# A change to a kernel

A Trainium2 kernel in raw Bass. Each change is traced through the code before it is run; then its result is given, and at the end why.

## The inputs

From the reference program:

~~~python
kernel_name = 'mk_gnn_ffn_d1_gnn_r8_29a998'
~~~

The reference program's inputs, by name, type and shape:

~~~text
x: float32 [6250, 512]
src: int32 [100000]
dst: int32 [100000]
edge_attr_20: float32 [100000, 20]
edge_attr_3: float32 [100000, 3]
edge_weight: float32 [100000]
L0_gnn_W_in2f_s: float32 [128, 128]
L0_gnn_W_in2f_v: float32 [128, 128]
L0_gnn_Wf1: float32 [20, 128]
L0_gnn_bf1: float32 [128]
L0_gnn_Wf2: float32 [128, 768]
L0_gnn_bf2: float32 [768]
L0_gnn_W1_s: float32 [256, 128]
L0_gnn_W1_v: float32 [256, 128]
L0_gnn_W2_s: float32 [128, 128]
L0_gnn_W2_v: float32 [128, 128]
L0_ffn_Wa: float32 [3, 160, 160]
L0_ffn_ba: float32 [3, 160]
L0_ffn_Ws: float32 [3, 160, 160]
L0_ffn_bs: float32 [3, 160]
~~~

## The kernel

This version passes the check below. Parts that the changes do not touch are left out, as marked.

~~~python
from contextlib import ExitStack
import numpy as np
import concourse.bass as bass
from concourse import mybir
F32 = mybir.dt.float32
BF16 = mybir.dt.bfloat16
F16 = mybir.dt.float16
I32 = mybir.dt.int32
ALU = mybir.AluOpType
ACT = mybir.ActivationFunctionType
AX = mybir.AxisListType
N = 6250
E = 100000
C = 128
D = 4 * C
NRBF = 20
P = 125
TPG = 4
GE = TPG * P
NG = E // GE
NT = N // P
WIN = 48
MAXP = (N + WIN - 1) // WIN
NP = N + WIN
# ... lines 25 to 32 left out
LOWS = 1 << LOW_BITS
HIGHS = ((N - 1) >> (BUCKET_BITS + LOW_BITS)) + 1
SRC, RCUT, UNIT, DST = C, C + 1, C + 2, C + 5
ROW = C + 6
class Steps:
    def __init__(self, sem, ahead=0):
        self.sem, self.ahead = sem, ahead
    def start(self, eng):
        if self.ahead:
            eng.sem_inc(self.sem, self.ahead)
    def wait(self, eng, step):
        eng.wait_ge(self.sem, step + 1 + self.ahead)
    def wait_apart(self, eng, step, passed):
        self.wait(eng, step)
        eng.sem_inc(passed, 1)
class Item:
    def __init__(self, g, it, slot, use, total):
        self.g, self.it, self.slot, self.use, self.total = g, it, slot, use, total
        self.first = isinstance(g, int) and g == 0
        self.fresh = isinstance(g, int) and g < 4
    def later(self, n):
        if isinstance(self.g, int) and self.g + n >= self.total:
# ... lines 55 to 60 stand in the diff
    for s in range(lead):
        body(item(k, 0, s, total))
    turns = (total - lead - reach) // 4
    with eng.Fori(0, turns) as i:
        for s in range(4):
            body(item(k, i, s + lead, total))
    for s in range(total - lead - 4 * turns):
        body(item(k, turns, s + lead, total))
def alloc(nc, ctx):
    def sb(name, shape, dt=F32):
        return ctx.enter_context(nc.sbuf_tensor(name, shape, dt))
    def ps(name, shape, dt=F32):
        return ctx.enter_context(nc.psum_tensor(name, shape, dt))
    def sem(name):
        return ctx.enter_context(nc.semaphore(name))
    return sb, ps, sem
def setup_and_nodes(nc, a, keep):
    with ExitStack() as ctx:
        sb, ps, sem = alloc(nc, ctx)
# ... lines 80 to 103 left out
        ident = keep["ident"]
# ... lines 105 to 108 left out
        s_w = sem("s_w")
# ... lines 110 to 134 left out
        def _(sp):
# ... lines 136 to 143 left out
            def load(tile):
                nxt = tile.later(4)
                if nxt:
                    normed.wait(sp, tile.it)
                    sp.dma_start(x_t[:, tile.slot, :], a["x"][bass.ds(nxt.g * P, P), :]).then_inc(s_x[tile.slot], 16)
            over(sp, 0, NT, 4, load)
        @block.gpsimd
        def _(pool):
            pool.memset(ident[:, :], 0.0).then_inc(s_id, 1)
# ... lines 153 to 155 left out
            pool.iota(keep["win_iota_int"][:, :], pattern=[[1, WIN]], base=0, channel_multiplier=0).then_inc(s_win, 1)
# ... lines 157 to 162 left out
            pool.iota(keep["row_iota_int"][:, :], pattern=[[1, C]], base=0, channel_multiplier=0).then_inc(s_win, 1)
            pool.iota(keep["part_iota_int"][:, :], pattern=[[0, 1]], base=0, channel_multiplier=1).then_inc(s_win, 1)
            pool.iota(keep["ends_iota_int"][:, :, :], pattern=[[GE - 1, 2], [GE, NG]], base=0, channel_multiplier=0).then_inc(s_win, 1)
# ... lines 166 to 180 left out
            pool.tensor_tensor(rsq[:, 0, :], rsq[:, 0, :], rsq[:, 1, :], ALU.add).then_inc(s_sq, 1)
            pool.wait_ge(s_sq, 2)
            pool.tensor_tensor(rsq[:, 0, :], rsq[:, 0, :], rsq[:, 2, :], ALU.add).then_inc(s_sq, 1)
            pool.wait_ge(s_ready, 32)
        @block.scalar
        def _(act):
            act.dma_start(wf2_raw[:, :], a["Wf2"][:, 0:D]).then_inc(s_w, 16)
            act.dma_start(bf2_raw[:, :], a["bf2"][:, 0:D].to_broadcast([P, D])).then_inc(s_w, 16)
            act.dma_start(w1_raw[:, 0:2, :], a["W1_s"].rearrange("(f h) c -> f h c", h=2)).then_inc(s_w, 16)
            act.dma_start(w1_raw[:, 2:4, :], a["W1_v"].rearrange("(f h) c -> f h c", h=2)).then_inc(s_w, 16)
            act.dma_start(w2_raw[:, 0, :], a["W2_s"]).then_inc(s_w, 16)
            act.dma_start(w2_raw[:, 1, :], a["W2_v"]).then_inc(s_w, 16)
            copied.start(act)
            for s in range(4):
                act.sem_inc(s_rows_out[s], 16)
            act.wait_ge(s_w_in, 32)
            nc.scalar.mul(w_in_s[:, :, :], w_in[:, :, :], RC).then_inc(s_setup, 1)
            act.wait_ge(s_w, 16 * 6)
# ... lines 199 to 204 left out
            def roots(tile):
                var.wait(act, tile.it)
                nc.scalar.activation(std[:, tile.slot:tile.slot + 1], mv[:, tile.slot, 1:2], ACT.Sqrt,
                                     bias=eps[:, 0:1]).then_inc(root.sem, 1)
            def body(tile):
# ... lines 210 to 214 left out
                act.dma_start(a["table"][bass.ds(tile.g * P, P), :], rows[:, tile.slot, :]).then_inc(s_rows_out[tile.slot], 16)
            def copy(tile):
                turned.wait(act, tile.it)
                projected.wait(act, tile.it - 4)
                nc.scalar.copy(xT[:, tile.slot, :, :], psT[tile.slot][:, :, :]).then_inc(copied.sem, 1)
# ... lines 220 to 228 left out
        def _(pe):
# ... lines 230 to 233 left out
            def turn(tile):
                normed.wait(pe, tile.it)
                copied.wait(pe, tile.it - 4)
                for b in range(4):
                    part = xn[:, tile.slot, 0:C] if b == 0 else xn[:, tile.slot, C + b - 1:C + b - 1 + 3 * C - 2:3]
                    last = nc.tensor.transpose(psT[tile.slot][:, b, :], part, ident[0:P, 0:P])
                last.then_inc(turned.sem, 1)
            def body(tile):
# ... lines 242 to 245 left out
                for b in range(4):
                    last = nc.tensor.matmul(psR[tile.slot][:, b, :], xT[:, tile.slot, b, :],
                                            w_in_s[:, min(b, 1), :], start=True, stop=True)
                last.then_inc(projected.sem, 1)
# ... lines 250 to 252 left out
        def _(dve):
            chain = [0]
            def link(ins):
                chain[0] += 1
                ins.then_inc(s_v, 1)
# ... lines 258 to 269 left out
            def moments(tile):
                dve.wait_ge(s_x[tile.slot], tile.use * 16 + 16)
# ... lines 272 to 282 left out
            def body(tile):
# ... lines 284 to 288 left out
                dve.wait_ge(s_rows_out[tile.slot], tile.use * 16 + 16)
# ... lines 290 to 306 left out
def count_edges(nc, a, keep):
    with ExitStack() as ctx:
        sb, ps, sem = alloc(nc, ctx)
# ... lines 310 to 348 left out
        def _(pe):
            counted.start(pe)
            def count(gr):
                hot_made.wait(pe, gr.it)
                stored.wait(pe, gr.it - 4)
                for t in range(TPG):
                    last = nc.tensor.matmul(ps_c[gr.slot][:, t * LOWS:(t + 1) * LOWS], high_hot[gr.slot][:, t, :],
                                            low4[gr.slot][:, t, :], start=True, stop=True)
                last.then_inc(counted.sem, 1)
# ... lines 358 to 364 left out
        def _(dve):
            chain = [0]
            def link(ins):
                chain[0] += 1
                ins.then_inc(s_v, 1)
# ... lines 370 to 394 left out
            nc.vector.tensor_reduce(row_total[:, :], total[:, :], AX.X, ALU.add).then_inc(s_row, 1)
# ... lines 396 to 400 left out
            for j in range(LOWS):
                ins = nc.vector.scalar_tensor_tensor(out=ended[:, :, :], in0=keep["ends_iota"][0:HIGHS, :, :], scalar=end[:, j:j + 1],
# ... lines 403 to 405 left out
            ins.then_inc(s_ended, 1)
# ... lines 407 to 414 left out
            nc.vector.tensor_scalar(keep["base"][:, :], ps_base[0:1, 0:NG], float(BUCKET), None, ALU.mult)
# ... lines 416 to 422 left out
def place_edges(nc, a, keep):
    with ExitStack() as ctx:
        sb, ps, sem = alloc(nc, ctx)
        fT = [sb(f"fT{s}", [NRBF + 1, GE]) for s in range(4)]
# ... lines 427 to 459 left out
        def _(sp):
            sp.wait_ge(s_ones, 1)
            def load(gr):
                spread_out.wait(sp, gr.it - 4)
                sp.dma_start(fT[gr.slot][0:NRBF, :], a["edge_attr_20"][:, bass.ds(gr.g * GE, GE)]).then_inc(s_f[gr.slot], 16)
# ... lines 465 to 476 left out
        def _(act):
            hidden_read.start(act)
            nc.scalar.preload_act_table_set("natural_log_exp_and_others")
            def body(gr):
# ... lines 481 to 484 left out
                if not gr.fresh:
                    act.wait_ge(s_out[gr.slot], gr.use * 64)
                nc.scalar.activation(rows[gr.slot][:, :, 0:C], ps_h[c][:, :, :], ACT.Relu).then_inc(hidden_read.sem, 1)
# ... lines 488 to 490 left out
                nc.scalar.activation(b[:, :, :], b[:, :, :], ACT.Ln, scale=0.5, bias=keep["half"][0:P, 0:1]).then_inc(log_made.sem, 1)
            over(act, 0, NG, 2, body, lead=4)
        @block.tensor
        def _(pe):
            spread_out.start(pe)
            looked.start(pe)
            def spread(gr):
                pe.wait_ge(s_f[gr.slot], gr.use * 16 + 16)
# ... lines 499 to 505 left out
                for i, out in enumerate((ps_key[gr.slot % 2], ps_high[gr.slot % 2])):
                    for t in range(TPG):
                        last = nc.tensor.matmul(out[:, t * P:(t + 1) * P], keys4[gr.slot][:, t, i:i + 1].to_broadcast([P, C]),
                                                keep["ident16"][0:P, 0:P], start=True, stop=True)
                last.then_inc(spread_out.sem, 1)
            def look_up(gr):
                high_made.wait(pe, gr.it)
                picked_made.wait(pe, gr.it - 1)
                for t in range(TPG):
                    last = nc.tensor.matmul(ps_look[:, t * LOWS:(t + 1) * LOWS], high_T[gr.slot % 2][:, t * P:(t + 1) * P],
                                            keep["places"][:, :, bass.ds(gr.g * TPG + t, 1)].rearrange("p l a -> p (l a)"),
                                            start=True, stop=True)
                last.then_inc(looked.sem, 1)
# ... lines 519 to 525 left out
        def _(dve):
            for st in (keys_made, high_made, ranked, picked_made, row_made):
                st.start(dve)
            for s in range(4):
                ins = nc.vector.memset(fT[s][:, :], 1.0)
            ins.then_inc(s_ones, 1)
            def keys(gr):
                spread_out.wait(dve, gr.it - 4)
                nc.vector.tensor_copy(keyf[gr.slot][:, :], keep["keys"][:, bass.ds(gr.g * TPG, TPG), 0]).then_inc(keyf_made.sem, 1)
                nc.vector.tensor_copy(keys4[gr.slot][:, :, :], keep["keys"][:, bass.ds(gr.g * TPG, TPG), :]).then_inc(keys_made.sem, 1)
            def from_psum(gr):
# ... lines 537 to 543 left out
                for t in range(TPG):
                    ins = nc.vector.scalar_tensor_tensor(out=same[c][:, t, :], in0=ps_key[c][0:P, t * P:(t + 1) * P],
                                                         scalar=keyf[gr.slot][:, t:t + 1], in1=keep["earlier"][0:P, 0:P],
                                                         op0=ALU.is_equal, op1=ALU.mult, accum_out=rank[c][:, t:t + 1])
                ins.then_inc(ranked.sem, 1)
            def to_row(gr):
                c = gr.slot % 2
                looked.wait(dve, gr.it)
                nc.vector.tensor_tensor(picked[c][:, :, :], ps_look[:, 0:TPG * LOWS].rearrange("p (t l) -> p t l", l=LOWS),
                                        keep["low_hot"][:, bass.ds(gr.g * TPG, TPG), :], ALU.mult).then_inc(picked_made.sem, 1)
                picked_made.wait(dve, gr.it)
                nc.vector.tensor_reduce(first_of[c][:, :], picked[c][:, :, :], AX.X, ALU.add).then_inc(first_made.sem, 1)
                log_made.wait(dve, gr.it)
                r = rows[gr.slot]
                nc.vector.tensor_tensor(r[:, :, 0:C], r[:, :, 0:C], size[c][:, :, :], ALU.add)
                nc.vector.tensor_copy(r[:, :, C:ROW], keep["edge"][:, bass.ds(gr.g * TPG, TPG), :])
                ranked.wait(dve, gr.it)
                first_made.wait(dve, gr.it)
                nc.vector.tensor_tensor(place[gr.slot][:, :], first_of[c][:, :], rank[c][:, :], ALU.add).then_inc(row_made.sem, 1)
            keys(item(0, 0, 0, NG))
            keys(item(0, 0, 1, NG))
            from_psum(item(0, 0, 0, NG))
# ... lines 566 to 572 left out
def sum_edges(nc, a, keep):
    with ExitStack() as ctx:
        sb, ps, sem = alloc(nc, ctx)
# ... lines 576 to 580 left out
        cut = [sb(f"cut{s}", [P, TPG, 4]) for s in range(2)]
        eq = sb("eq", [P, TPG, WIN])
        vu = sb("vu", [P, TPG, 3, C])
        dot2 = sb("dot2", [P, TPG, C])
        dot = [sb(f"dot{s}", [P, TPG, C]) for s in range(2)]
# ... lines 586 to 596 stand in the diff
        s_base = sem("s_base")
        s_zero = sem("s_zero")
        s_zero_v = sem("s_zero_v")
        h_turned = Steps(sem("h_turned"), 2)
        h_done = Steps(sem("h_done"), 2)
# ... lines 602 to 611 left out
        sum_made = Steps(sem("sum_made"), 16)
        sum_copied = Steps(sem("sum_copied"), 2)
        out_made = Steps(sem("out_made"), 2)
        added = Steps(sem("added"), 1)
        block = ctx.enter_context(nc.Block())
        def passes(eng):
            return eng.Fori(0, eng.value_load(keep["passes"][0:1, 0:1], min_val=1, max_val=MAXP))
        @block.sync
        def _(sp):
            by_group = a["sorted"].rearrange("(g p t) r -> p g (t r)", p=P, t=TPG)
            with passes(sp) as k:
                def load(gr):
                    sum_made.wait(sp, (gr.it - 4) * TPG + 3)
                    sp.dma_start(rows[gr.slot][:, :, :].rearrange("p t r -> p (t r)"),
                                 by_group[:, bass.ds(gr.g, 1), :].rearrange("p a r -> p (a r)")).then_inc(s_rows[gr.slot], 16)
                over(sp, k, NG, 3, load)
        @block.gpsimd
        def _(pool):
            nc.gpsimd.memset(keep["node_sums"][:, 2:4, :], 0.0).then_inc(s_zero, 1)
            pool.wait_ge(s_zero, 1)
            dot_made.start(pool)
            def wait(steps, step):
                steps.wait_apart(pool, step, s_gate)
            with passes(pool) as k:
                def gather(gr):
                    wait(msg_made, (gr.it - 4) * TPG + 3)
                    pool.wait_ge(s_rows[gr.slot], gr.use * 16 + 16)
                    pool.sem_inc(s_gate, 1)
                    pool.tensor_copy(dst4[gr.slot][:, :], rows[gr.slot][:, :, DST]).then_inc(dst_made.sem, 1)
                    wait(dst_made, gr.it)
                    for t in range(TPG):
                        pool.indirect_dma_start(got[gr.slot][:, t, :, :].rearrange("p b c -> p (b c)"), None, a["table"],
                                                bass.IndirectOffsetOnAxis(ap=dst4[gr.slot][:, t:t + 1], axis=0)
                                                ).then_inc(s_got[gr.slot], 16)
                def dots(gr):
                    wait(vu_made, gr.it)
                    wait(msg_made, (gr.it - 2) * TPG + 3)
                    pool.tensor_tensor(dot2[:, :, :], vu[:, :, 0, :], vu[:, :, 1, :], ALU.add).then_inc(dot_half.sem, 1)
                    wait(dot_half, gr.it)
                    pool.tensor_tensor(dot[gr.slot % 2][:, :, :], dot2[:, :, :], vu[:, :, 2, :], ALU.add).then_inc(dot_made.sem, 1)
                g0 = item(k, 0, 0, NG)
# ... lines 653 to 662 left out
        def _(act):
            vu_made.start(act)
            h_done.start(act)
            sum_copied.start(act)
            with passes(act) as k:
                def copy_hidden(gr):
                    h_turned.wait(act, gr.it)
                    w_made.wait(act, (gr.it - 2) * TPG + 3)
                    nc.scalar.copy(hT[gr.slot % 2][:, :], ps_h[:, 0:GE]).then_inc(h_done.sem, 1)
                def turn(gr):
                    act.wait_ge(s_got[gr.slot], gr.use * 64 + 64)
                    act.wait_ge(s_rows[gr.slot], gr.use * 16 + 16)
                    dot_made.wait(act, gr.it - 1)
                    for t in range(TPG):
                        for i in range(3):
# ... lines 678 to 687 stand in the diff
                def body(gr):
                    nxt = gr.later(1)
# ... lines 690 to 700 stand in the diff
            w_made.start(pe)
            sum_made.start(pe)
            out_made.start(pe)
            with passes(pe) as k:
                def hidden(gr):
                    pe.wait_ge(s_rows[gr.slot], gr.use * 16 + 16)
                    h_done.wait(pe, gr.it - 1)
                    for t in range(TPG):
                        last = nc.tensor.transpose(ps_h[:, t * P:(t + 1) * P], rows[gr.slot][:, t, 0:C], keep["ident"][0:P, 0:P])
                    last.then_inc(h_turned.sem, 1)
# ... lines 711 to 718 left out
                def add_up(slot, it, t):
                    msg_made.wait(pe, it * TPG + t)
                    if t == 0:
                        hot_made.wait(pe, it)
                        sum_copied.wait(pe, it - 2)
                    m, o, acc = msg[t], hot[slot % 2], ps_sum[slot % 2]
                    for b, cols, hots in ((0, slice(0, 1), slice(0, 1)), (1, slice(2, 5), slice(1, 4)),
                                          (2, slice(1, 2), slice(0, 1)), (3, slice(5, 6), slice(0, 1)),
                                          (4, slice(6, 7), slice(0, 1)), (5, slice(7, 8), slice(0, 1))):
                        last = nc.tensor.matmul(acc[:, cols, :].rearrange("p b w -> p (b w)"), m[:, b, :],
                                                o[:, t, hots, :].rearrange("p b w -> p (b w)"),
# ... lines 730 to 746 stand in the diff
                    for t in range(TPG):
                        weights(gr, t)
                        if t >= 2:
                            add_up(gr.slot, gr.it, t - 2)
                        elif not gr.first:
# ... lines 752 to 763 stand in the diff
                s.start(dve)
            nc.vector.memset(keep["node_sums"][:, 0:2, :], 0.0).then_inc(s_zero_v, 1)
            dve.wait_ge(s_zero_v, 1)
            dve.wait_ge(s_zero, 1)
            with passes(dve) as k:
                def numbers(gr):
                    dve.wait_ge(s_rows[gr.slot], gr.use * 16 + 16)
# ... lines 771 to 774 left out
                    nc.vector.tensor_tensor(col[c][:, :], r[:, :, SRC], keep["base_all"][:, bass.ds(gr.g, 1)].to_broadcast([P, TPG]),
                                            ALU.subtract).then_inc(num_made.sem, 1)
                def one_hots(gr):
                    num_made.wait(dve, gr.it)
                    nc.vector.tensor_tensor(eq[:, :, :], keep["win_iota"][:, :].unsqueeze(1).to_broadcast([P, TPG, WIN]),
                                            col[gr.slot % 2][:, :].unsqueeze(2).to_broadcast([P, TPG, WIN]),
                                            ALU.is_equal).then_inc(eq_made.sem, 1)
                def scale_hots(gr):
                    eq_made.wait(dve, gr.it)
                    sum_made.wait(dve, (gr.it - 2) * TPG + 3)
                    c = gr.slot % 2
                    nc.vector.tensor_tensor(hot[c][:, :, :, :], eq[:, :, :].unsqueeze(2).to_broadcast([P, TPG, 4, WIN]),
                                            cut[c][:, :, :].unsqueeze(3).to_broadcast([P, TPG, 4, WIN]),
                                            ALU.mult).then_inc(hot_made.sem, 1)
                def add_bias(gr, t):
                    w_made.wait(dve, gr.it * TPG + t)
                    msg_made.wait(dve, gr.it * TPG + t - 2)
                    nc.vector.tensor_tensor(wb[t % 2][:, :, :], ps_w[t][:, :, :], keep["bias"][:, :, :],
                                            ALU.add).then_inc(biased.sem, 1)
                def messages(gr, t):
                    if t == 0:
                        dve.wait_ge(s_got[gr.slot], gr.use * 64 + 64)
                        dot_made.wait(dve, gr.it)
                    biased.wait(dve, gr.it * TPG + t)
                    sum_made.wait(dve, (gr.it - 1) * TPG + t)
                    m, w, x = msg[t], wb[t % 2], got[gr.slot]
                    nc.vector.tensor_tensor(m[:, 0:2, :], w[:, 0:2, :], x[:, t, 0:1, :].to_broadcast([P, 2, C]), ALU.mult)
# ... lines 802 to 814 stand in the diff
                scale_hots(g0)
# ... lines 816 to 828 stand in the diff
                dve.wait_ge(s_base, k * 2 + 2)
NCH = 25
TPC = NT // NCH
NC_ = TPC * P
SOFT = 5 * NC_
# ... lines 834 to 840 left out
N_WEIGHTS = 36
NF = 5
def finish(nc, a, keep):
    with ExitStack() as ctx:
        sb, ps, sem = alloc(nc, ctx)
        x = sb("x", [P, 4, TPC, D])
        xl = sb("xl", [P, 4, TPC, D])
        st = [sb(f"st{s}", [C, 4, NC_]) for s in range(4)]
        soft = [sb(f"fsoft{s}", [C, SOFT]) for s in range(2)]
        stats = sb("fstats", [P, 4, TPC, 6])
        mv = sb("fmv", [P, 4, TPC, 2])
        std = sb("fstd", [P, 4, TPC])
        rstd = sb("frstd", [P, 4, TPC])
# ... lines 854 to 857 left out
        score = sb("score", [P, 2, TPC, 4, 16])
        best = sb("best", [P, 2, TPC, 4])
        any16 = sb("any16", [P, 2, TPC, 4])
        flags = sb("flags", [P, 2, TPC, 3])
        feats = sb("feats", [P, 2, TPC, 2, NF])
        mask = sb("mask", [P, 4, TPC, 4])
        fT = sb("ffT", [C, 2, 4 * P])
# ... lines 865 to 870 stand in the diff
        yr = sb("yr", [P, TPC, 2])
        yc = sb("yc", [P, TPC])
        hot = sb("fhot", [P, TPC, 2, 16])
        l1 = sb("l1", [C, 3, C])
        l2 = sb("l2", [C, 7, C])
        l3 = sb("l3", [C, 3, 4])
        b2 = sb("b2", [C, 3])
        ps_x = [ps(f"ps_x{t}", [P, 4, C]) for t in range(TPC)]
        ps_f = ps("ps_f", [C, 512])
        ps_l = [ps(f"ps_l{b}", [C, 512]) for b in range(4)]
        ps_y = ps("ps_y", [P, 512])
        y_ps = ps_y[:, 0:TPC * 2 * 4].rearrange("p (t q o) -> p t q o", q=2, o=4)
        s_zero = sem("f_zero")
        s_w = sem("f_w")
# ... lines 885 to 897 left out
        stat = Steps(sem("f_stat"))
        var = Steps(sem("f_var"))
        root = Steps(sem("f_root"))
        inv = Steps(sem("f_inv"))
        normed = Steps(sem("f_normed"))
# ... lines 903 to 910 stand in the diff
        done = Steps(sem("f_done"))
        dve_front = Steps(sem("dve_front"))
# ... lines 913 to 918 stand in the diff
        @block.sync
        def _(sp):
            for s in range(4):
                sp.dma_start(x[:, s, :, :], rows_of[s]).then_inc(s_x[s], 16)
            sp.wait_ge(s_zero, 1)
            wa, ws = a["Wa"], a["Ws"]
            weights = []
            for w, col in ((wa, (0, 0, C, 2, 0)), (ws, (1, 1, C, 2, HI))):
                first_block, _, _, rest_block, at = col
                for r, rows in ((0, slice(0, 2)), (2, slice(FLAG_IN, FLAG_IN + 2))):
                    weights.append((l1[r:r + 2, first_block, :], w[0, rows, 0:C]))
                    weights.append((l1[r:r + 2, rest_block, at:at + HI], w[0, rows, C:GE_DIM]))
            for m, bias in ((0, a["ba"]), (1, a["bs"])):
                weights.append((l1[4:5, m, :], bias[0:1, 0:C]))
                weights.append((l1[4:5, 2, m * HI:(m + 1) * HI], bias[0:1, C:GE_DIM]))
                weights.append((b2[:, m:m + 1], bias[1:2, 0:C].rearrange("a c -> c a")))
                weights.append((b2[m * HI:(m + 1) * HI, 2:3], bias[1:2, C:GE_DIM].rearrange("a c -> c a")))
                for o, q in ((0, RESULT), (2, CARRY_OUT)):
                    weights.append((b3[:, o + m:o + m + 1], bias[2:3, q:q + 1].to_broadcast([P, 1])))
            for m, w in ((0, wa), (1, ws)):
                weights.append((l2[:, 2 * m, :], w[1, 0:C, 0:C]))
                weights.append((l2[m * HI:(m + 1) * HI, 2 * m + 1, :], w[1, C:GE_DIM, 0:C]))
                weights.append((l2[:, 4 + m, m * HI:(m + 1) * HI], w[1, 0:C, C:GE_DIM]))
                weights.append((l2[m * HI:(m + 1) * HI, 6, m * HI:(m + 1) * HI], w[1, C:GE_DIM, C:GE_DIM]))
                for o, q in ((0, RESULT), (2, CARRY_OUT)):
                    weights.append((l3[:, m, o + m:o + m + 1], w[2, 0:C, q:q + 1]))
                    weights.append((l3[m * HI:(m + 1) * HI, 2, o + m:o + m + 1], w[2, C:GE_DIM, q:q + 1]))
            with nc.allow_non_contiguous_dma(reason="a few columns of the weights"):
                for dst, src in weights:
                    sp.dma_start(dst, src).then_inc(s_w, 16)
            assert len(weights) == N_WEIGHTS
            def move(ch):
                done.wait(sp, ch.it)
                sp.dma_start(out_rows[bass.ds(ch.g, 1)].rearrange("a p t d -> (a p) t d") if not isinstance(ch.g, int) else out_rows[ch.g],
                             x[:, ch.slot, :, :]).then_inc(s_out[ch.slot], 16)
                nxt = ch.later(4)
                if nxt:
                    sp.wait_ge(s_out[ch.slot], ch.use * 16 + 16)
                    sp.dma_start(x[:, ch.slot, :, :],
                                 rows_of[bass.ds(nxt.g, 1)].rearrange("a p t d -> (a p) t d") if not isinstance(nxt.g, int) else rows_of[nxt.g]
                                 ).then_inc(s_x[ch.slot], 16)
            over(sp, 0, NCH, 4, move)
            for s in range(4):
                sp.wait_ge(s_out[s], 16 * (NCH // 4 + (s < NCH % 4)))
        @block.gpsimd
        def _(pool):
            def wait(steps, step):
                steps.wait_apart(pool, step, s_gate)
            pool.iota(iota16_int[:, :], pattern=[[1, 16]], base=0, channel_multiplier=0).then_inc(s_iota, 1)
            def fetch(ch):
                wait(w2_done, ch.it - 4)
                pool.tensor_copy(st[ch.slot][:, :, :], keep["node_sums"][:, :, bass.ds(ch.g * NC_, NC_)]).then_inc(sums_here.sem, 1)
            def body(ch):
# ... lines 972 to 974 left out
                pool.tensor_tensor(x[:, ch.slot, :, :], x[:, ch.slot, :, :], xl[:, ch.slot, :, :], ALU.add).then_inc(added.sem, 1)
            pool.wait_ge(s_soft, 1)
            for s in range(3):
                fetch(item(0, 0, s, NCH))
            pool.wait_ge(s_soft, N // SOFT)
            over(pool, 0, NCH, 4, body)
# ... lines 981 to 987 stand in the diff
                if n >= 2:
                    act.wait_ge(s_soft, n - 1)
                nc.scalar.activation(b[:, :], keep["node_sums"][:, 0, n * SOFT:(n + 1) * SOFT], ACT.Abs).then_inc(s_abs, 1)
                act.wait_ge(s_abs, n + 1)
                nc.scalar.activation(b[:, :], b[:, :], ACT.Exp, scale=-1.0).then_inc(s_exp, 1)
                act.wait_ge(s_exp, n + 1)
                nc.scalar.activation(b[:, :], b[:, :], ACT.Ln, scale=0.5, bias=keep["half"][:, 0:1]).then_inc(s_ln, 1)
            def roots(ch):
                var.wait(act, ch.it)
# ... lines 997 to 1015 stand in the diff
            def body(ch):
# ... lines 1017 to 1027 stand in the diff
                s.start(pe)
            def through_w2(ch):
                sums_here.wait(pe, ch.it)
                x1_done.wait(pe, ch.it - 1)
                for t in range(TPC):
                    for b in range(4):
                        last = nc.tensor.matmul(ps_x[t][:, b, :], st[ch.slot][:, b, t * P:(t + 1) * P],
                                                keep["w2"][:, min(b, 1), :], start=True, stop=True)
                last.then_inc(w2_done.sem, 1)
            def turn(ch):
                feats_done.wait(pe, ch.it)
                f_copied.wait(pe, ch.it - 1)
                for q in range(2):
                    for t in range(TPC):
                        last = nc.tensor.transpose(ps_f[0:NF, (q * TPC + t) * P:(q * TPC + t + 1) * P],
                                                   feats[:, ch.slot % 2, t, q, :], keep["ident"][0:P, 0:P])
                last.then_inc(turned.sem, 1)
# ... lines 1045 to 1089 stand in the diff
                s.start(dve)
            for t in (l1, l2, l3):
                nc.vector.memset(t[:, :, :], 0.0)
            nc.vector.memset(b2[:, :], 0.0).then_inc(s_zero, 1)
            nc.vector.memset(feats[:, :, :, :, :], 1.0)
            nc.vector.memset(eps[:, :], EPS)
            nc.vector.memset(fT[:, :, :], 0.0).then_inc(s_zero, 1)
            dve.wait_ge(s_zero, 2)
            for n in range(N // SOFT):
                dve.wait_ge(s_ln, n + 1)
                v = keep["node_sums"][:, 0, n * SOFT:(n + 1) * SOFT]
                nc.vector.scalar_tensor_tensor(out=v, in0=v, scalar=0.0, in1=soft[n % 2][:, :], op0=ALU.max,
                                               op1=ALU.add).then_inc(s_soft, 1)
            dve.wait_ge(s_iota, 1)
            nc.vector.tensor_copy(iota16[:, :], iota16_int[:, :]).then_inc(s_v, 1)
            dve.wait_ge(s_v, 1)
# ... lines 1106 to 1112 stand in the diff
                dve.wait_ge(s_x[c], ch.use * 16 + 16)
                w2_done.wait(dve, ch.it)
                for t in range(TPC):
                    nc.vector.tensor_tensor(x[:, c, t, 0:C], x[:, c, t, 0:C], ps_x[t][:, 0, :], ALU.add)
                    v = x[:, c, t, C:D].rearrange("p (d i) -> p d i", i=3)
                    last = nc.vector.tensor_tensor(v, v, ps_x[t][:, 1:4, :].rearrange("p i d -> p d i"), ALU.add)
                last.then_inc(x1_done.sem, 1)
                x1_done.wait(dve, ch.it)
                for t in range(TPC):
                    last = nc.vector.bn_stats(stats[:, c, t, :], x[:, c, t, :])
                last.then_inc(stat.sem, 1)
                stat.wait_apart(dve, ch.it, s_gate_v)
                for t in range(TPC):
                    last = nc.vector.bn_aggr(mv[:, c, t, :], stats[:, c, t, :])
                last.then_inc(var.sem, 1)
            def decode(ch):
# ... lines 1129 to 1132 left out
                for t in range(TPC):
                    last = nc.vector.tensor_scalar(xl[:, c, t, :], x[:, c, t, :], mv[:, c, t, 0:1], rstd[:, c, t:t + 1],
                                                   ALU.subtract, ALU.mult)
                last.then_inc(normed.sem, 1)
                normed.wait(dve, ch.it)
                nc.vector.scalar_tensor_tensor(out=score[:, h].rearrange("p t n j -> p t (n j)"), in0=xl[:, c, :, NIB:NIB + 64],
                                               scalar=0.5, in1=weight16[:, :, :].rearrange("p n j -> p (n j)").unsqueeze(1).to_broadcast([P, TPC, 64]),
# ... lines 1140 to 1142 left out
                nc.vector.tensor_copy(feats[:, h, :, :, 2:4], xl[:, c, :, FLAG:FLAG + 2].unsqueeze(2).to_broadcast([P, TPC, 2, 2])
# ... lines 1144 to 1157 left out
            def outputs(it, c):
                def step(n, ins):
                    ins.then_inc(dve_tail.sem, 1)
                    dve_tail.wait(dve, it * TAIL + n)
                l3_done.wait(dve, it)
                nc.vector.tensor_tensor(y[:, :, :, :], y_ps, b3[:, :].unsqueeze(1).unsqueeze(1).to_broadcast([P, TPC, 2, 4]),
                                        ALU.add).then_inc(y_read.sem, 1)
                y_read.wait(dve, it)
                for t in range(TPC):
                    ins = nc.vector.tensor_tensor(yy[:, t].rearrange("p q (o m) -> p q o m", m=2), y[:, t].rearrange("p q (o m) -> p q o m", m=2),
                                                  mask[:, c, t, 0:2].unsqueeze(1).unsqueeze(1).to_broadcast([P, 2, 2, 2]), ALU.mult)
                step(0, ins)
                step(1, nc.vector.tensor_tensor(ym[:, :, :, :], yy[:, :, :, 0:4:2], yy[:, :, :, 1:4:2], ALU.add))
# ... lines 1171 to 1173 left out
                nc.vector.tensor_scalar(yr[:, :, :], yr[:, :, :], float(2 ** 23), None, ALU.add).then_inc(dve_tail.sem, 1)
# ... lines 1175 to 1177 left out
                nc.vector.tensor_tensor(hot[:, :, :, :], iota16[:, :].unsqueeze(1).unsqueeze(1).to_broadcast([P, TPC, 2, 16]),
                                        yr[:, :, :].unsqueeze(3).to_broadcast([P, TPC, 2, 16]), ALU.is_equal).then_inc(hot_made.sem, 1)
                hot_made.wait(dve, it)
                for t in range(TPC):
                    ins = nc.vector.tensor_scalar(hot[:, t, :, :], hot[:, t, :, :], mask[:, c, t, 2:3], 2.0, ALU.mult, ALU.mult)
                ins.then_inc(hot_scaled.sem, 1)
                hot_scaled.wait(dve, it)
                added.wait(dve, it)
                o = x[:, c, :, OUTPUT:OUTPUT + 32]
                nc.vector.tensor_tensor(o, o, hot[:, :, :, :].rearrange("p t q j -> p t (q j)"), ALU.add)
                o = x[:, c, :, OUTPUT + 32]
                nc.vector.tensor_tensor(o, o, yc[:, :], ALU.add).then_inc(done.sem, 1)
            hot_made = Steps(s_hot)
            hot_scaled = Steps(s_hot_scaled)
            c0, c1 = (item(0, 0, s, NCH) for s in range(2))
            add_rows(c0)
            add_rows(c1)
            decode(c0)
            def body(ch):
                if ch.later(1):
                    decode(ch.later(1))
                if ch.later(2):
# ... lines 1200 to 1205 stand in the diff
    with ExitStack() as ctx:
        sb, ps, sem = alloc(nc, ctx)
        keep = {
            "ident": sb("ident", [C, C]),
            "w2": sb("w2", [C, 2, C]),
            "half": sb("half", [C, 1]),
        }
        keep.update({
            "base": sb("base", [1, NG], I32),
            "base_all": sb("base_all", [P, NG]),
            "passes": sb("passes", [1, 1], I32),
            "win_iota_int": sb("win_iota_int", [P, WIN], I32),
            "win_iota": sb("win_iota", [P, WIN]),
            "wf2": sb("wf2", [C, 4, C]),
            "bias": sb("bias", [P, 4, C]),
            "w1": sb("w1", [C, 4, C]),
        })
        with ExitStack() as place_ctx:
            sb, ps, sem = alloc(nc, place_ctx)
# ... lines 1225 to 1243 left out
        sb, ps, sem = alloc(nc, ctx)
        keep["node_sums"] = ctx.enter_context(nc.sbuf_tensor("node_sums", [C, 4, NP], F32))
# ... lines 1246 to 1280 left out
~~~

## The check

Each version is built for the chip and then run in the instruction-level simulator with its race detector on. The run must end, and the outputs must be finite and agree with the reference within bounds. A version can fail by a data race, a semaphore race, a deadlock, NaN or inf, wrong values, a read of memory that it has not written, or a refusal by the build. The simulator fills memory that was never written with NaN and refuses most reads of bytes that still belong to an earlier tile.

## Change 1, to the kernel above

~~~diff
--- before.py
+++ after.py
@@ -55,6 +55,8 @@
             return None
         s = self.slot + n
         return Item(self.g + n, self.it + n, s % 4, self.use + s // 4, self.total)
+    def pair(self, n=0):
+        return self.use * 2 + (self.slot + n) // 2
 def item(k, i, s, total):
     return Item(i * 4 + s, k * total + i * 4 + s, s % 4, k * (total // 4) + i + s // 4, total)
 def over(eng, k, total, reach, body, lead=1):
@@ -586,11 +588,11 @@
         hot = [sb(f"hot{s}", [P, TPG, 4, WIN]) for s in range(2)]
         wb = [sb(f"wb{s}", [P, 4, C]) for s in range(2)]
         msg = [sb(f"msg{s}", [P, 6, C]) for s in range(TPG)]
-        sums = [sb(f"sums{s}", [C, 8, WIN]) for s in range(2)]
+        sums = [sb(f"sums{s}", [C, 8, 2, WIN]) for s in range(2)]
         ps_h = ps("ps_h", [C, 512])
         ps_w = [ps(f"ps_w{t}", [P, 4, C]) for t in range(TPG)]
         ps_sum = [ps(f"ps_sum{s}", [C, 8, WIN]) for s in range(2)]
-        ps_out = ps("ps_out", [C, 8, WIN])
+        ps_out = ps("ps_out", [C, 4, 2, WIN])
         s_rows = [sem(f"s_rows{s}") for s in range(4)]
         s_got = [sem(f"s_got{s}") for s in range(4)]
         s_gate = sem("s_gate")
@@ -678,10 +680,11 @@
                             last = nc.scalar.activation(vu[:, t, i, :], got[gr.slot][:, t, 1 + i, :], ACT.Copy,
                                                         scale=rows[gr.slot][:, t, UNIT + i:UNIT + i + 1])
                     last.then_inc(vu_made.sem, 1)
-                def copy_sums(gr, it):
-                    sum_made.wait(act, it * TPG + 3)
-                    out_made.wait(act, it - 2)
-                    nc.scalar.copy(sums[gr][:, :, :], ps_sum[gr][:, :, :]).then_inc(sum_copied.sem, 1)
+                def copy_sums(after):
+                    sum_made.wait(act, (after.it - 1) * TPG + 3)
+                    out_made.wait(act, after.pair(-1) - 2)
+                    of = (after.slot - 1) % 4
+                    nc.scalar.copy(sums[of // 2][:, :, of % 2, :], ps_sum[of % 2][:, :, :]).then_inc(sum_copied.sem, 1)
                 g0 = item(k, 0, 0, NG)
                 turn(g0)
                 copy_hidden(g0)
@@ -690,11 +693,11 @@
                     if nxt:
                         copy_hidden(nxt)
                     if not gr.first:
-                        copy_sums((gr.slot + 1) % 2, gr.it - 1)
+                        copy_sums(gr)
                     if nxt:
                         turn(nxt)
                 over(act, k, NG, 2, body)
-                copy_sums(1, k * NG + NG - 1)
+                copy_sums(item(k, NG // 4, 0, NG))
         @block.tensor
         def _(pe):
             h_turned.start(pe)
@@ -730,17 +733,17 @@
                                                 start=(t == 0 and b == 0), stop=(t == TPG - 1 and b == 5),
                                                 skip_group_check=True)
                     last.then_inc(sum_made.sem, 1)
-                def through_w1(slot, it):
-                    sum_copied.wait(pe, it)
-                    added.wait(pe, it - 1)
-                    s = sums[slot % 2]
+                def through_w1(after):
+                    sum_copied.wait(pe, after.it - 1)
+                    added.wait(pe, after.it - 3)
+                    s = sums[(after.slot - 1) % 4 // 2]
                     w1 = keep["w1"]
-                    nc.tensor.matmul(ps_out[:, 0, :], w1[:, 0, :], s[:, 0, :], start=True, stop=False, skip_group_check=True)
-                    nc.tensor.matmul(ps_out[:, 0, :], w1[:, 1, :], s[:, 1, :], start=False, stop=False, skip_group_check=True)
-                    v = ps_out[:, 1:4, :].rearrange("p b w -> p (b w)")
-                    nc.tensor.matmul(v, w1[:, 2, :], s[:, 2:5, :].rearrange("p b w -> p (b w)"), start=False, stop=False,
-                                     skip_group_check=True)
-                    nc.tensor.matmul(v, w1[:, 3, :], s[:, 5:8, :].rearrange("p b w -> p (b w)"), start=False, stop=True,
+                    def flat(t):
+                        return t.rearrange("p b g w -> p (b g w)")
+                    nc.tensor.matmul(flat(ps_out[:, 0:1]), w1[:, 0, :], flat(s[:, 0:1]), start=True, stop=False, skip_group_check=True)
+                    nc.tensor.matmul(flat(ps_out[:, 0:1]), w1[:, 1, :], flat(s[:, 1:2]), start=False, stop=False, skip_group_check=True)
+                    nc.tensor.matmul(flat(ps_out[:, 1:4]), w1[:, 2, :], flat(s[:, 2:5]), start=False, stop=False, skip_group_check=True)
+                    nc.tensor.matmul(flat(ps_out[:, 1:4]), w1[:, 3, :], flat(s[:, 5:8]), start=False, stop=True,
                                      skip_group_check=True).then_inc(out_made.sem, 1)
                 hidden(item(k, 0, 0, NG))
                 def body(gr):
@@ -752,12 +755,12 @@
                             add_up(gr.slot + 1, gr.it - 1, t + 2)
                         if t == 0 and gr.later(1):
                             hidden(gr.later(1))
-                        if t == 2 and not gr.first:
-                            through_w1(gr.slot + 1, gr.it - 1)
+                        if t == 2 and gr.slot % 2 == 0 and not gr.first:
+                            through_w1(gr)
                 over(pe, k, NG, 2, body)
                 for t in (2, 3):
                     add_up(1, k * NG + NG - 1, t)
-                through_w1(1, k * NG + NG - 1)
+                through_w1(item(k, NG // 4, 0, NG))
         @block.vector
         def _(dve):
             for s in (biased, num_made, hot_made, msg_made, added):
@@ -802,13 +805,16 @@
                     nc.vector.tensor_tensor(m[:, 2, :], w[:, 2, :], dot[gr.slot % 2][:, t, :], ALU.mult)
                     nc.vector.tensor_tensor(m[:, 3:6, :], w[:, 3:4, :].to_broadcast([P, 3, C]), x[:, t, 1:4, :],
                                             ALU.mult).then_inc(msg_made.sem, 1)
-                def add_window(g, it):
-                    start = dve.value_load(keep["base"][0:1, bass.ds(g, 1)] if not isinstance(g, int) else keep["base"][0:1, g:g + 1],
-                                           min_val=0, max_val=N)
-                    out_made.wait(dve, it)
-                    added.wait(dve, it - 1)
-                    part = keep["node_sums"][:, :, bass.ds(start, WIN)]
-                    nc.vector.tensor_tensor(part, ps_out[:, 0:4, :], part, ALU.add).then_inc(added.sem, 1)
+                def add_windows(after):
+                    for n in range(2):
+                        g = after.g - 2 + n
+                        at = keep["base"][0:1, g:g + 1] if isinstance(g, int) else keep["base"][0:1, bass.ds(g, 1)]
+                        start = dve.value_load(at, min_val=0, max_val=N)
+                        if n == 0:
+                            out_made.wait(dve, after.pair() - 1)
+                        added.wait(dve, after.it - 3 + n)
+                        part = keep["node_sums"][:, :, bass.ds(start, WIN)]
+                        nc.vector.tensor_tensor(part, ps_out[:, :, n, :], part, ALU.add).then_inc(added.sem, 1)
                 g0 = item(k, 0, 0, NG)
                 numbers(g0)
                 one_hots(g0)
@@ -816,13 +822,13 @@
                 def body(gr):
                     for t in range(TPG):
                         add_bias(gr, t)
-                        if t == TPG - 1 and not gr.first:
-                            add_window(gr.g - 1, gr.it - 1)
+                        if t == TPG - 1 and gr.slot % 2 == 0 and not gr.first:
+                            add_windows(gr)
                         if t < 3 and gr.later(1):
                             (numbers, one_hots, scale_hots)[t](gr.later(1))
                         messages(gr, t)
                 over(dve, k, NG, 2, body)
-                add_window(NG - 1, k * NG + NG - 1)
+                add_windows(item(k, NG // 4, 0, NG))
                 e, b = keep["base_all"], keep["base"]
                 nc.vector.tensor_scalar(e[:, :], e[:, :], float(WIN), None, ALU.add).then_inc(s_base, 1)
                 nc.vector.tensor_scalar(b[:, :], b[:, :], float(WIN), float(N), ALU.add, ALU.min).then_inc(s_base, 1)
@@ -865,6 +871,7 @@
         h1 = sb("h1", [C, 3, 4 * P])
         h2 = sb("h2", [C, 2, 3, 4 * P])
         b3 = sb("b3", [P, 4])
+        yT = sb("yT", [4, 2, 4 * P])
         y = sb("y", [P, TPC, 2, 4])
         yy = sb("yy", [P, TPC, 2, 4])
         ym = sb("ym", [P, TPC, 2, 2])
@@ -903,8 +910,8 @@
         feats_done = Steps(sem("feats_done"))
         turned = Steps(sem("f_turned"), 2)
         f_copied = Steps(sem("f_copied"), 1)
-        layer_made = Steps(sem("layer_made"), 12)
-        relu_made = Steps(sem("relu_made"), 4)
+        layer_made = Steps(sem("layer_made"), 14)
+        layer_read = Steps(sem("layer_read"), 7)
         l3_done = Steps(sem("l3_done"), 2)
         y_read = Steps(sem("y_read"), 1)
         added = Steps(sem("f_added"))
@@ -913,6 +920,9 @@
         dve_tail = Steps(sem("dve_tail"))
         s_hot = sem("f_hot")
         s_hot_scaled = sem("f_hot_scaled")
+        OUTS = 7
+        def bank(ch, n):
+            return ps_l[(ch.slot * OUTS + n) % 4]
         block = ctx.enter_context(nc.Block())
         rows_of = a["x"].rearrange("(n t p) d -> n p t d", t=TPC, p=P)
         out_rows = a["out"].rearrange("(n t p) d -> n p t d", t=TPC, p=P)
@@ -981,7 +991,7 @@
         @block.scalar
         def _(act):
             f_copied.start(act)
-            relu_made.start(act)
+            layer_read.start(act)
             nc.scalar.preload_act_table_set("natural_log_exp_and_others")
             for n in range(N // SOFT):
                 b = soft[n % 2]
@@ -997,19 +1007,23 @@
                 nc.scalar.activation(std[:, ch.slot, :], mv[:, ch.slot, :, 1], ACT.Sqrt, bias=eps[:, 0:1]).then_inc(root.sem, 1)
             def copy_feats(ch):
                 turned.wait(act, ch.it)
-                layer_made.wait(act, (ch.it - 2) * 6 + 2)
+                layer_made.wait(act, (ch.it - 2) * OUTS + 2)
                 nc.scalar.copy(fT[0:NF, ch.slot % 2, :], ps_f[0:NF, 0:4 * P]).then_inc(f_copied.sem, 1)
             def relus1(ch):
-                layer_made.wait(act, (ch.it - 1) * 6 + 5)
+                layer_made.wait(act, (ch.it - 1) * OUTS + 6)
                 for b in range(3):
-                    layer_made.wait(act, ch.it * 6 + b)
-                    nc.scalar.activation(h1[:, b, :], ps_l[(ch.slot * 6 + b) % 4][:, 0:4 * P], ACT.Relu).then_inc(relu_made.sem, 1)
+                    layer_made.wait(act, ch.it * OUTS + b)
+                    nc.scalar.activation(h1[:, b, :], bank(ch, b)[:, 0:4 * P], ACT.Relu).then_inc(layer_read.sem, 1)
+            def copy_y(ch):
+                l3_done.wait(act, ch.it - 3)
+                layer_made.wait(act, ch.it * OUTS + 3)
+                nc.scalar.copy(yT[:, (ch.slot - 1) % 2, :], bank(ch, 3)[0:4, 0:4 * P]).then_inc(layer_read.sem, 1)
             def relus2(ch):
-                l3_done.wait(act, ch.it - 2)
+                layer_made.wait(act, (ch.it - 1) * OUTS + 3)
                 for b in range(3):
-                    layer_made.wait(act, ch.it * 6 + 3 + b)
-                    nc.scalar.activation(h2[:, ch.slot % 2, b, :], ps_l[(ch.slot * 6 + 3 + b) % 4][:, 0:4 * P], ACT.Relu,
-                                         bias=b2[:, b:b + 1]).then_inc(relu_made.sem, 1)
+                    layer_made.wait(act, ch.it * OUTS + 4 + b)
+                    nc.scalar.activation(h2[:, ch.slot % 2, b, :], bank(ch, 4 + b)[:, 0:4 * P], ACT.Relu,
+                                         bias=b2[:, b:b + 1]).then_inc(layer_read.sem, 1)
             for s in range(2):
                 roots(item(0, 0, s, NCH))
             copy_feats(item(0, 0, 0, NCH))
@@ -1017,11 +1031,16 @@
                 relus1(ch)
                 if ch.later(1):
                     copy_feats(ch.later(1))
+                if ch.first:
+                    act.sem_inc(layer_read.sem, 1)
+                else:
+                    copy_y(ch)
                 if ch.later(2):
                     roots(ch.later(2))
                 relus2(ch)
             act.wait_ge(s_w, 16 * N_WEIGHTS)
             over(act, 0, NCH, 4, body)
+            copy_y(item(0, NCH // 4, NCH % 4, NCH))
         @block.tensor
         def _(pe):
             for s in (w2_done, turned, layer_made, l3_done):
@@ -1045,45 +1064,54 @@
             def layer1(ch):
                 f_copied.wait(pe, ch.it)
                 for b in range(3):
-                    relu_made.wait(pe, ch.it * 6 + b - 4)
-                    nc.tensor.matmul(ps_l[(ch.slot * 6 + b) % 4][:, 0:4 * P], l1[:, b, :], fT[:, ch.slot % 2, :],
+                    layer_read.wait(pe, ch.it * OUTS + b - 4)
+                    nc.tensor.matmul(bank(ch, b)[:, 0:4 * P], l1[:, b, :], fT[:, ch.slot % 2, :],
                                      start=True, stop=True).then_inc(layer_made.sem, 1)
-            def layer2(ch):
-                relu_made.wait(pe, ch.it * 6 + 2)
-                for b, ins in enumerate((((0, 0), (2, 1)), ((1, 2), (2, 3)), ((0, 4), (1, 5), (2, 6)))):
-                    for n, (i, w) in enumerate(ins):
-                        last = nc.tensor.matmul(ps_l[(ch.slot * 6 + 3 + b) % 4][:, 0:4 * P], l2[:, w, :], h1[:, i, :],
-                                                start=(n == 0), stop=(n == len(ins) - 1))
-                    last.then_inc(layer_made.sem, 1)
+            def layer2(ch, b):
+                layer_read.wait(pe, ch.it * OUTS + 2)
+                ins = (((0, 0), (2, 1)), ((1, 2), (2, 3)), ((0, 4), (1, 5), (2, 6)))[b]
+                for n, (i, w) in enumerate(ins):
+                    last = nc.tensor.matmul(bank(ch, 4 + b)[:, 0:4 * P], l2[:, w, :], h1[:, i, :],
+                                            start=(n == 0), stop=(n == len(ins) - 1))
+                last.then_inc(layer_made.sem, 1)
             def layer3(ch):
-                relu_made.wait(pe, ch.it * 6 + 5)
-                y_read.wait(pe, ch.it - 1)
+                layer_read.wait(pe, ch.it * OUTS - 1)
+                for b in range(3):
+                    last = nc.tensor.matmul(bank(ch, 3)[0:4, 0:4 * P], l3[:, b, :], h2[:, (ch.slot - 1) % 2, b, :],
+                                            start=(b == 0), stop=(b == 2))
+                last.then_inc(layer_made.sem, 1)
+            def turn_back(ch):
+                layer_read.wait(pe, ch.it * OUTS + 3)
+                y_read.wait(pe, ch.it - 2)
                 for q in range(2):
                     for t in range(TPC):
-                        for b in range(3):
-                            at = (q * TPC + t) * P
-                            last = nc.tensor.matmul(y_ps[:, t, q, :], h2[:, ch.slot % 2, b, at:at + P], l3[:, b, :],
-                                                    start=(b == 0), stop=(b == 2))
+                        at = (q * TPC + t) * P
+                        last = nc.tensor.matmul(y_ps[:, t, q, :], yT[:, (ch.slot - 1) % 2, at:at + P], keep["ident"][0:4, 0:4],
+                                                start=True, stop=True)
                 last.then_inc(l3_done.sem, 1)
-            def before(ch):
-                s = (ch.slot - 1) % 4
-                return Item(None, ch.it - 1, s, None, NCH)
             def body(ch):
                 layer1(ch)
                 if ch.later(2):
                     through_w2(ch.later(2))
                 if ch.later(1):
                     turn(ch.later(1))
+                if ch.first:
+                    pe.sem_inc(layer_made.sem, 1)
+                else:
+                    layer3(ch)
+                layer2(ch, 0)
                 if not ch.first:
-                    layer3(before(ch))
-                layer2(ch)
-            pe.wait_ge(s_w, 16 * N_WEIGHTS)
-            pe.wait_ge(s_zero, 2)
+                    turn_back(ch)
+                layer2(ch, 1)
+                layer2(ch, 2)
             through_w2(item(0, 0, 0, NCH))
             through_w2(item(0, 0, 1, NCH))
+            pe.wait_ge(s_zero, 2)
             turn(item(0, 0, 0, NCH))
+            pe.wait_ge(s_w, 16 * N_WEIGHTS)
             over(pe, 0, NCH, 4, body)
-            layer3(item(0, NCH // 4, 0, NCH))
+            layer3(item(0, NCH // 4, NCH % 4, NCH))
+            turn_back(item(0, NCH // 4, NCH % 4, NCH))
         @block.vector
         def _(dve):
             for s in (x1_done, y_read):
@@ -1106,7 +1134,6 @@
             nc.vector.tensor_scalar(weight16[:, :, :], iota16[:, :].unsqueeze(1).to_broadcast([P, 4, 16]), -1.0, 16.0,
                                     ALU.mult, ALU.add).then_inc(s_v, 1)
             dve.wait_ge(s_v, 2)
-            dve.wait_ge(s_w, 16 * N_WEIGHTS)
             FRONT, TAIL = 4, 5
             def add_rows(ch):
                 c = ch.slot
@@ -1200,6 +1227,7 @@
                     add_rows(ch.later(2))
                 if not ch.first:
                     outputs(ch.it - 1, (ch.slot - 1) % 4)
+            dve.wait_ge(s_w, 16 * N_WEIGHTS)
             over(dve, 0, NCH, 4, body)
             outputs(NCH - 1, (NCH - 1) % 4)
 def build(nc, a):
~~~

### Trace

1. The hunks, in order.
 - `Item.pair`: a new index, `use * 2 + (slot + n) // 2`.
 - `sums` grows to [C, 8, 2, WIN]; `ps_out` becomes [C, 4, 2, WIN].
 - ACT `copy_sums(after)`: new waits on `sum_made` and `out_made`, new indices of `sums` and `ps_sum`; flush with `item(k, NG // 4, 0, NG)`.
 - PE `through_w1(after)`: four wider matmuls, once per two groups, waits on `sum_copied` and `added`.
 - DVE `add_windows`: two windows per call, waits on `out_made` and `added`.
 - `finish`: new `yT`; `layer_made` starts 14 ahead, `layer_read` (formerly `relu_made`) 7 ahead; `bank(ch, n)` picks among four `ps_l` with `OUTS = 7`.
 - ACT: `copy_y`, renumbered waits, a lone `sem_inc`, a final `copy_y`.
 - PE: `layer3` into a `ps_l` bank, `turn_back` into `ps_y`, layer 2 split, a lone `sem_inc`, moved setup waits, final calls.
 - DVE: the `s_w` wait moves to just before `over`.

2. Is `pair` equal to half of `it`? NG = 200, so `it = 4*use + slot`, also across passes. `pair()` at it 2 is 1, and `pair(-1)` at slot 0 is `2*use - 1`, the floor of (it-1)/2. At the flush, `item(k, 50, 0, 200)` with k = 0 has it 200, use 50, slot 0, so `pair(-1)` is 99. The index closes.

3. `copy_sums` at it 1 copies group 0: `of = 0`, `sums[0][:, :, 0, :]` from `ps_sum[0]`, wait on `out_made` step -2, value 1 against the starting 2. At it 6 it copies group 5: `of = 1`, pair 2, `sums[0]` again, wait on `out_made` step 0, which is when pair 0 was read. At it 200, `of = 3`, `sums[1]`, half 1, `ps_sum[1]`, which matches `slot % 2` in `add_up`. No overwrite of a live half is found.

4. `through_w1` runs at slots 2 and 0. At it 2 it waits for `sum_copied` step 1 (both copies, both from ACT) and `added` step -1. At it 4 it waits for `added` step 1, so both windows of pair 0 are out of `ps_out`. The outputs are 96 and 288 columns, and the tile is 4*2*48*4 = 1536 bytes, inside one 2 KiB bank. Only the first matmul has `start=True`. By the Trainium skill's PSUM page it clears the bits of the whole bank, so the first write to `1:4` overwrites and the next adds. The result is right.

5. `add_windows` at it 2 reads bases 0 and 1, waits for `out_made` step 0, then for `added` steps -1 and 0. The second wait orders the overlap of two windows in `node_sums`. At the flush it takes groups 198 and 199 with `out_made` step 99. Calls at 2, 4, ..., 198 and 200 cover every group once. Can the new place of the wait block? DVE stands before `messages(gr, 3)`; PE reaches `through_w1` at t = 2, needing messages 0 only, and ACT needs `sum_made` of gr-1, which PE issued at t = 1. There is no cycle.

6. Space. `sums` adds 3072 bytes and `yT` adds 2*500*4 = 4000. The large tiles of `finish` come to about 100768 + 32768 + 16000 + 10000 + 4000 + 6000 + 12000 + 4000 + 5200 bytes, plus roughly 13 KB of small and kept tiles, about 204 KB against about 212,800. The stage before is smaller. `finish` uses 2 + 1 + 4 + 1 = 8 PSUM banks.

7. The numbering in `finish`, in the steady state: per chunk PE makes outputs 0, 1, 2 (`layer1`), 3 (`layer3` of the chunk before), then 4, 5, 6 (`layer2`). ACT reads them in that order. Bank reuse is four outputs back: `layer1` waits for it*7+b-4, `layer3` for it*7-1, which is both 3-4 and the last h2 of chunk it-1, `layer2` for it*7+2. `bank` uses slot*7, equal to it*7 modulo 4. h1 is released by (it-1)*7+6, h2 by (it-1)*7+3, fT by (it-2)*7+2, and yT by `l3_done` it-3. All agree.

8. New operands: `layer3` gives [4, 500] from `l3[:, b, :]` and h2. ACT copies exactly `[0:4, 0:500]` to `yT`. `turn_back` multiplies `yT` [4, 125] with `ident[0:4, 0:4]` into [125, 4]. All bytes read are written first, and the output is fp32 in PSUM. Of the DVE lines before the moved `s_w` wait, none printed reads a weight; `b3` is read only in `outputs`. PE still waits for `s_w` before the first `layer1`.

9. The lone increments in chunk 0: `pe.sem_inc(layer_made.sem, 1)` follows three matmuls, and `act.sem_inc(layer_read.sem, 1)` follows three relus and `copy_feats`. Could they land early? The Trainium skill's PSUM page says a sequencer instruction waits only for dispatch of earlier engine instructions. `layer2(0, 0)` waits for `layer_read` at 10 = 7+3. With two relus complete plus the lone increment, it could be met before `h1[:, 2, :]` is written. Between them ACT waits for `turned` of chunk 1, which does not depend on the last relu. This is a possible early meeting, not a certain one; the separation in time, a wait and a copy, is large.

10. The last trips of `finish`. NCH = 25; `over` peels g = 0, runs turns = (25-1-4)//4 = 5 for g = 1..20, then g = 21..24. Each body raises `layer_made` by 3+1+3 = 7, the lone increment standing in for output 3 at g = 0. After `over` the semaphore holds 14 + 25*7 = 189, so steps 0..174 are met. `layer_read` holds 7 + 175 = 182.

11. The flush: `item(0, 6, 1, 25)` has it = 25 and slot 1. PE runs `layer3`: it waits for `layer_read` step 25*7-1 = 174, value 182, which is met. It issues three matmuls and raises `layer_made` by one, to 190. ACT runs `copy_y`: `l3_done` step 22 is met, then `layer_made.wait(act, ch.it * OUTS + 3)` asks for step 178, value 178+1+14 = 193.

12. Does anything supply the missing three? There is no `layer1` for chunk 25, and no `sem_inc` after `over` on either engine. The only starts are the ones in the preambles. `layer_made` stops at 190 and ACT stands for ever. PE meets the mirror case in `turn_back`: `layer_read.wait(pe, 178)` asks for 178+1+7 = 186, while the count is 182 and would be 183 even after the copy. `l3_done` step 24 never comes, so DVE stands in `outputs(24, 0)` and SP in the last `move`.

13. Weighing: the paired-window part is consistent. The lone increments of step 9 come earlier in time but only may be met out of order. The flush fault is certain on every schedule: the step index counts three outputs of a chunk 25 that is never run. The forecast is a hang at the end of `finish`, with a semaphore complaint about the lone increments as the second possibility.

Verdict before the run: it deadlocks (chance of passing: 3 in 100).

### Result

The version failed with a semaphore race.

~~~text
SemaphoreRace: PE (I-5095) increments semaphore 221:layer_made from 17 to 18 and is not ordered after Activation (I-4751)'s wait for it >= 15, which can be met by PE (I-5074) (incremented it to 15) and also by this update: on hardware the wait may pass after either.
~~~

## Trying a fix

Step 9 found it: the lone PE increment (17 to 18) is not ordered after the matmul completions behind ACT's wait for 15; `layer_read` has the twin at 10. An own-engine wait for step 2 orders each. Step 12's flush must expect output 0, not 3.

~~~diff
--- before.py
+++ after.py
@@ -1015,7 +1015,7 @@
                     layer_made.wait(act, ch.it * OUTS + b)
                     nc.scalar.activation(h1[:, b, :], bank(ch, b)[:, 0:4 * P], ACT.Relu).then_inc(layer_read.sem, 1)
-            def copy_y(ch):
+            def copy_y(ch, n=3):
                 l3_done.wait(act, ch.it - 3)
-                layer_made.wait(act, ch.it * OUTS + 3)
+                layer_made.wait(act, ch.it * OUTS + n)
                 nc.scalar.copy(yT[:, (ch.slot - 1) % 2, :], bank(ch, 3)[0:4, 0:4 * P]).then_inc(layer_read.sem, 1)
             def relus2(ch):
@@ -1033,4 +1033,5 @@
                     copy_feats(ch.later(1))
                 if ch.first:
+                    layer_read.wait(act, 2)
                     act.sem_inc(layer_read.sem, 1)
                 else:
@@ -1041,5 +1042,5 @@
             act.wait_ge(s_w, 16 * N_WEIGHTS)
             over(act, 0, NCH, 4, body)
-            copy_y(item(0, NCH // 4, NCH % 4, NCH))
+            copy_y(item(0, NCH // 4, NCH % 4, NCH), 0)
         @block.tensor
         def _(pe):
@@ -1081,6 +1082,6 @@
                                             start=(b == 0), stop=(b == 2))
                 last.then_inc(layer_made.sem, 1)
-            def turn_back(ch):
-                layer_read.wait(pe, ch.it * OUTS + 3)
+            def turn_back(ch, n=3):
+                layer_read.wait(pe, ch.it * OUTS + n)
                 y_read.wait(pe, ch.it - 2)
                 for q in range(2):
@@ -1097,4 +1098,5 @@
                     turn(ch.later(1))
                 if ch.first:
+                    layer_made.wait(pe, 2)
                     pe.sem_inc(layer_made.sem, 1)
                 else:
@@ -1112,5 +1114,5 @@
             over(pe, 0, NCH, 4, body)
             layer3(item(0, NCH // 4, NCH % 4, NCH))
-            turn_back(item(0, NCH // 4, NCH % 4, NCH))
+            turn_back(item(0, NCH // 4, NCH % 4, NCH), 0)
         @block.vector
         def _(dve):
~~~

The waits for 17 and 10 put each lone increment after the three completions that earlier waits count. Each engine waits only for its own issued work, so no cycle appears. In the flush, `copy_y` asks for 175+15 = 190 and `turn_back` for 175+8 = 183, exactly the final counts; `bank(ch, 3)` stays the same on both engines. The remaining risk is a fault in `finish` that the early stop hid. Chance of passing: 84 in 100.

The patched version passed the check.

The pass confirms the two waits and the flush steps together; no run had only one of them, and the patched version was not run on a chip. The patch cures the race: each bare increment now follows its engine's three completions. In chunk 0 alone, PE and ACT now each stop until their own three outputs are done. The message named `layer_made` only; the twin on `layer_read` is read from the code.

## Why change 1 failed

The rule that decides the case: for a wait for at least a count, an increment that the wait did not count, but that could meet it in place of one it counted, is safe only when it is ordered after the wait, or after the increments that the wait counted. The Trainium skill's PSUM page adds that the sequencer waits only for dispatch of earlier engine instructions, so a bare `sem_inc` is no completion signal.

Before the change, the only bare increments of these semaphores stood in the preambles, ahead of all the work. On a chip the fault could do harm too: ACT could read a `ps_l` bank before its matmul has written it (not run).

The trace in hindsight. Steps 9 and 13 went wrong in the weighing. Step 9 quoted `pe.sem_inc(layer_made.sem, 1)` and the right fact about dispatch, then worked only the `layer_read` case. It closed on "the separation in time, a wait and a copy, is large". Time is not order: the waits in `through_w2` and `turn`, between `layer1` and the increment, are for other work and, as the message shows, do not order the increment behind the matmuls. The same sum on `layer_made` gives 14 + 1 against ACT's wait for 15.

Step 13 then ranked the certain hang above a race called only possible. The checker objects as soon as a wait can be met by an increment that is ordered neither after the wait nor after the increments it counts, and this one stands in chunk 0, long before the flush.

The hang of steps 11 and 12 was never reached in a run, since the race stopped the failing version first. Its arithmetic holds, 193 against 190 and 186 against 183, and the patched version changes those two waits as well.

To carry over. When a bare `sem_inc` fills a skipped place in a semaphore that engine instructions also raise, check, for each wait that does not count it, that it is ordered after that wait or after the increments that the wait counts. A wait by the issuing engine for its own earlier increments gives the second order, where those are the ones counted.
